# Two graph layers: edge-weighted messages, normalised update, then gated recurrent update

A Trainium2 kernel in raw Bass, and a series of changes to it. Each change is traced through the code, then its result is given.

The kernel runs explicit instruction streams on the engines and orders them with named semaphores. A preparation phase counts edges per block of 128 nodes: the vector engine builds one-hots, the tensor engine sums them, and the scalar engine counts destinations with `ACT.Sign` sums into `below`. The 212500 edges are then handled as 208 groups of 1024, whose messages are scattered to `msgs` by indirect DMA and summed block by block into `acc_a`. After an update and normalisation the rows go to `x1d`, are gathered again per edge, summed into `acc_b` and `acc_a`, and pass through a gated recurrent update to `out`. During preparation `acc_a` and `acc_b` are cut up as scratch, so semaphore waits also protect those shared bytes.

## The inputs

The reference program's inputs, by name, type and shape:

~~~text
x: float32 [12500, 128]
src: int32 [212500]
dst: int32 [212500]
edge_attr_8: float32 [212500, 8]
edge_weight1: float32 [212500, 1]
L0_gnn_W1: float32 [8, 128]
L0_gnn_b1: float32 [128]
L0_gnn_W2: float32 [128, 128]
L0_gnn_b2: float32 [128]
L0_gnn_Wself: float32 [128, 128]
L0_gnn_bself: float32 [128]
L0_gnn_Wcat: float32 [256, 128]
L0_gnn_bcat: float32 [128]
L1_gnn_W_in: float32 [128, 128]
L1_gnn_b_in: float32 [128]
L1_gnn_W_out: float32 [128, 128]
L1_gnn_b_out: float32 [128]
L1_gnn_w_ih: float32 [384, 256]
L1_gnn_w_hh: float32 [384, 128]
L1_gnn_b_ih: float32 [384]
L1_gnn_b_hh: float32 [384]
~~~

## The kernel

This version passes the check below. Parts that the changes do not touch are left out, as marked.

~~~python
import concourse.bass as bass
from concourse import mybir
from concourse.alu_op_type import AluOpType as ALU
from contextlib import ExitStack
N, E, D, A = 12500, 212500, 128, 8
P = 128
TG = 8
GE = TG * P
NG = -(-E // GE)
NG += NG % 2
EP = NG * GE
T = NG * TG
NB = -(-N // P)
NPAD = NB * P
NBP = NB + 1
PAD = NPAD
NQ = 104
QE = EP // NQ
QG = QE // GE
RW = 136
U0, U1 = 2 * P, P
NS = 32
V0 = -(-(E // U0 + NB) // NS) * NS
V1 = -(-(E // U1 + NB) // NS) * NS
CW = D + 1
SB = 7
EPS = 1e-5
FORCE_GENERAL = 0
SHOW = 1
class Steps:
    def __init__(self, eng, sem):
        self.eng, self.sem, self.n, self.it, self.per = eng, sem, 0, None, 0
    def loop(self, it, per):
        self.it, self.per, self.first = it, per, self.n
    def end(self, trips):
        assert self.n - self.first == self.per, (self.n - self.first, self.per)
        self.n, self.it = self.first + trips * self.per, None
    def value(self):
        return self.n if self.it is None else self.it * self.per + self.n
    def wait(self):
        self.eng.wait_ge(self.sem, self.value())
    def mark(self, ins):
        ins.then_inc(self.sem, 1)
        self.n += 1
    def link(self, ins):
        self.mark(ins)
        self.wait()
def need(eng, sem, value):
    if not isinstance(value, int) or value > 0:
        eng.wait_ge(sem, value)
def hold(pool, sem, value):
    if not isinstance(value, int) or value > 0:
        pool.wait_ge(sem, value)
        pool.nop(nofuse=True)
def gnn_kernel(nc, x, src, dst, edge_attr, W1, b1, W2, b2, Wself, bself, Wcat, bcat,
               W_in, b_in, W_out, b_out, w_ih, w_hh, b_ih, b_hh, out):
    f32, i32, bf16 = mybir.dt.float32, mybir.dt.int32, mybir.dt.bfloat16
    ACT, AX = mybir.ActivationFunctionType, mybir.AxisListType
    def dram(name, shape, dt):
        return nc.dram_tensor(name, shape, dt, kind="Internal").ap()
# ... lines 61 to 69 left out
    with ctx:
        def sb(name, shape, dt=f32):
            return ctx.enter_context(nc.sbuf_tensor(name, shape, dt))
        def sem(name):
            return ctx.enter_context(nc.semaphore(name))
# ... lines 75 to 109 left out
        ARENA = 11264
        arena = sb("arena", [P, ARENA])
        def cutter(whole, size):
            at = [0]
            def cut(n, dt=f32):
                words = n if dt != bf16 else -(-n // 2)
                got = whole[:, at[0]:at[0] + words]
                at[0] += words
                assert at[0] <= size, (at[0], size)
                return got if dt == f32 else got.bitcast(dt)
            return cut
# ... lines 121 to 156 left out
        ident_b = cut(P, bf16)
        rcnt = cut(NB).rearrange("p (n o) -> p n o", o=1)
        cut = cutter(arena, ARENA)
        grow = cut(NS * CW).rearrange("p (s c) -> p s c", s=NS)
        edge2 = cut(NS * 2).rearrange("p (s c) -> p s c", s=NS)
        oh1 = cut(2 * TG * P).rearrange("p (b s n) -> p b s n", b=2, s=TG)
        cut = cutter(acc_a, NBP * CW)
        dst_n = cut(QE, i32)
        src_n = cut(QE, i32)
        next_n = cut(QE, i32)
        tmp_n = cut(QE)
        tile_p = cut(GE, i32)
        signs = acc_a[:, 4 * QE + GE:5 * QE + GE].bitcast(bf16).rearrange("p (b e) -> p b e", b=2)
        rows_n = cut(QG * 3 * GE, bf16).rearrange("p (g r e) -> p g r e", g=QG, r=3)
        below = cut(2 * (NBP + 1))
        cut = cutter(acc_b, NBP * CW)
        base3d = acc_b[0:NBP, 0:T * 3 // 2].bitcast(bf16).rearrange("k (t c) -> k t c", c=3)
        onek_d = acc_b[:, T * 3 // 2:T * 3 // 2 + TG * NBP].bitcast(bf16).rearrange("p (s j k) -> p s j k", s=2, j=TG)
        pair_n = cut(QE * 2).rearrange("p (e c) -> p e c", c=2)
        src_p = cut(T, i32)
        blk_d = src_p[:, 0:T // 2].bitcast(bf16)
        dst_p = cut(T, i32)
        hist_s = cut(T)
        hist_d = cut(T)
        brow = cut(7 * D)
# ... lines 182 to 208 left out
        bank = [ctx.enter_context(nc.psum_tensor(f"bank{i}", [P, 512], f32)) for i in range(8)]
# ... lines 210 to 228 left out
        LAST = E - (NG - 1) * GE
        LP, LJ = LAST // TG, LAST % TG
        NLAST = E - (NQ - 1) * QE
        N_EDGES = 2 * (2 + (LJ > 0)) + 6
        PASSES = [(U0, V0, blk0, 0), (U1, V1, blk1s, 2), (U1, V1, blk1d, 4)]
        IT0, IT1, ITU = V0 // NS, V1 // NS, NB // (2 * SB)
        HCHUNK = 512
        def registers(eng, name, n):
            return [eng.alloc_register(f"{name}{i}") for i in range(n)]
        def load_table(eng, regs, row, v, top):
            eng.load(regs, vtab[row:row + 1, bass.ds(v, len(regs))])
            return [eng.snap(r, min_val=0, max_val=top) for r in regs]
        @block.sync
        def _(sp):
            sp.wait_ge(s["pads"], 5)
            for to, of in ((src_p, src), (dst_p, dst)):
                v = to.rearrange("p (g j) -> p g j", j=TG)
                sp.dma_start(v[:, 0:NG - 1, :], of[0:(NG - 1) * GE].rearrange("(g p j) -> p g j", p=P, j=TG)).then_inc(s["edges_in"], 16)
                sp.dma_start(v[0:LP, NG - 1, :], of[(NG - 1) * GE:(NG - 1) * GE + LP * TG].rearrange("(p j) -> p j", j=TG)).then_inc(s["edges_in"], 16)
                if LJ:
                    sp.dma_start(v[LP:LP + 1, NG - 1, 0:LJ], of[E - LJ:E].rearrange("(p j) -> p j", p=1)).then_inc(s["edges_in"], 16)
            for to, of, shift in ((src_n, src, 0), (dst_n, dst, 0), (next_n, dst, 1)):
                sp.dma_start(to[0:NQ - 1, :], of[shift:shift + (NQ - 1) * QE].rearrange("(q e) -> q e", e=QE)).then_inc(s["edges_in"], 16)
                sp.dma_start(to[NQ - 1:NQ, 0:NLAST - shift], of[(NQ - 1) * QE + shift:E].rearrange("(q e) -> q e", q=1)).then_inc(s["edges_in"], 16)
            sp.dma_start(xwin[0:N, :].rearrange("(a b) d -> a (b d)", a=100), x.rearrange("(a b) d -> a (b d)", a=100)).then_inc(s["xcopy"], 16)
            sp.wait_ge(s["pool_const"], 1)
# ... lines 255 to 258 left out
            sp.wait_ge(s["prep_out"], 1)
            sp.dma_start(rows3.rearrange("(q g) r e -> q (g r e)", g=QG), rows_n[0:NQ].rearrange("q g r e -> q (g r e)")).then_inc(s["lotab_out"], 16)
            sp.dma_start(winrow.rearrange("(q c) -> q c", c=QG * TG), lorow_i[0:NQ].rearrange("q g j -> q (g j)")).then_inc(s["lotab_out"], 16)
            sp.dma_start(dlist.rearrange("(q e) c -> q (e c)", e=QE), pair_n[0:NQ].rearrange("q e c -> q (e c)")).then_inc(s["lotab_out"], 16)
            sp.wait_ge(s["dve_weights"], 2)
            for c in range(3):
# ... lines 265 to 277 left out
            with sp.If(unsorted):
                with sp.Fori(0, NG) as g:
                    sp.wait_ge(s["slow_pool"], g + 1)
                    sp.dma_start(rowsb[:, 0, 0, :], rows3[bass.ds(g, 1), 2, :].to_broadcast([P, GE])).then_inc(s["slow_in"], 16)
                    sp.dma_start(drow, dlist[bass.ds(g * GE, GE), :].rearrange("(p j) c -> p j c", j=TG)).then_inc(s["slow_in"], 16)
            regs = registers(sp, "sp_win", 2 * TG)
# ... lines 284 to 307 left out
                    def window(j, done):
                        r = sp.snap(regs[b * TG + j], min_val=0, max_val=NPAD + EP - P)
                        sp.dma_start(win[:, b, j, :], xwin[bass.ds(r, P), :]).then_inc(done, 16)
# ... lines 311 to 326 left out
            def row_loads(it):
                offs = load_table(sp, regs0, 0, it * NS, EP - U0)
                for k in range(0, NS, 2):
                    need(sp, s["sum0_ready"], it * NS + k - S0 + 1)
                    sp.dma_start(mtile[:, k % S0, :, :], msgs[bass.ds(offs[k], U0), :].rearrange("(p i) c -> p i c", i=2)).then_inc(mtile_in[k % S0 // 4], 16)
# ... lines 332 to 335 left out
            def update_in(it):
                for h in range(2):
                    c = 2 * it + h
                    need(sp, s["u_added"], (c - 1) * SB)
                    sp.dma_start(ustage[:, h, 0], xwin[bass.ds(c * (SB * P), SB * P), :].rearrange("(n p) d -> p n d", p=P)).then_inc(x_staged[h], 16)
                    sp.dma_start(ustage[:, h, 1], sum_rows[:, bass.ds(c * SB, SB), :]).then_inc(x_staged[h], 16)
            sp.wait_ge(s["add0_done"], V0)
            update_in(0)
            with sp.Fori(1, ITU) as it:
                update_in(it)
            with sp.Fori(0, NB // SB) as c:
                sp.wait_ge(s["u_store"], c * SB + SB)
                sp.dma_start(x1d[bass.ds(c * (SB * P), SB * P), :].rearrange("(n p) d -> p n d", p=P),
                             sum_rows[:, bass.ds(c * SB, SB), :]).then_inc(s["x1_out"], 16)
            sp.wait_ge(s["x1_out"], 16 * (NB // SB))
            sp.wait_ge(s["aux_split"], 1)
            for c in range(3):
# ... lines 353 to 358 left out
                def edge2_loads(it):
                    offs = load_table(sp, regs1, row, it * NS, EP - U1)
                    for q in range(4):
                        need(sp, s["sum1_ready"], first + it * 4 + q - 3)
                        for k in range(TG):
                            of = msgs[bass.ds(offs[q * TG + k], U1), D:D + 2] if half == 0 else dlist[bass.ds(offs[q * TG + k], U1), :]
                            sp.dma_start(edge2[:, q * TG + k, :], of).then_inc(edge2_in[q], 16)
# ... lines 366 to 369 left out
            def gru_in(it):
                for h in range(2):
                    c = 2 * it + h
                    need(sp, s["g_out"], (c - 1) * SB)
                    for k in range(2):
                        sp.dma_start(gstage[:, h, k], mean_rows[k][:, bass.ds(c * SB, SB), 0:D]).then_inc(h_staged[h], 16)
                    sp.dma_start(gstage[:, h, 2], x1d[bass.ds(c * (SB * P), SB * P), :].rearrange("(n p) d -> p n d", p=P)).then_inc(h_staged[h], 16)
            sp.wait_ge(s["g_mean"], 2)
            gru_in(0)
# ... lines 379 to 381 left out
            with sp.Fori(0, NB // SB - 1) as c:
                sp.wait_ge(s["y_ready"], c * SB + SB)
                sp.dma_start(out[bass.ds(c * (SB * P), SB * P), :].rearrange("(n p) d -> p n d", p=P),
                             y_rows[:, bass.ds(c * SB, SB), 0:D]).then_inc(s["out_done"], 16)
            sp.wait_ge(s["y_ready"], NB)
            at, full = NB - SB, N // P
            sp.dma_start(out[at * P:full * P, :].rearrange("(n p) d -> p n d", p=P), y_rows[:, at:full, 0:D]).then_inc(s["out_done"], 16)
            sp.dma_start(out[full * P:N, :], y_rows[0:N - full * P, full, 0:D]).then_inc(s["out_done"], 16)
            sp.wait_ge(s["out_done"], 16 * (NB // SB + 1))
        @block.gpsimd
        def _(pool):
# ... lines 393 to 417 left out
            with pool.If(wide):
                with pool.Fori(0, NG) as g:
# ... lines 420 to 423 left out
                    hold(pool, s["slow_step"], g * (16 * (TG + 1)) + 16 * TG)
                    pool.dma_start(xwin[bass.ds(g * GE + NPAD, GE), :].rearrange("(j p) d -> p j d", p=P), win[:, 0, :, :]).then_inc(s["slow_step"], 16)
                    hold(pool, s["slow_step"], g * (16 * (TG + 1)) + 16 * (TG + 1))
            unsorted = pool.value_load(flag_i[0:1, 1:2], min_val=0, max_val=1)
            with pool.If(unsorted):
                with pool.Fori(0, NG) as g:
# ... lines 430 to 434 left out
                    pool.sem_inc(s["slow_pool"], 1)
                pool.dma_start(dlist.rearrange("(q e) c -> q (e c)", e=QE), dtmp.rearrange("(q e) c -> q (e c)", e=QE)).then_inc(s["list_copied"], 16)
                hold(pool, s["list_copied"], 16)
            pool.sem_inc(s["window_ready"], 1)
            pool.sem_inc(s["dst_sorted"], 1)
            def scatters(it):
                for b in range(2):
                    g = 2 * it + b
                    hold(pool, s["pos_ready"], g + 1)
                    hold(pool, s["key_ready"], 2 * g + 2)
                    hold(pool, s["msg_ready"], 2 * g + 2)
                    for j in range(TG):
                        pool.indirect_dma_start(msgs, bass.IndirectOffsetOnAxis(ap=pos[:, b, j:j + 1], axis=0), mrow[:, b, j, :], None).then_inc(scattered[b], 16)
            with pool.Fori(0, NG // 2) as it:
                scatters(it)
            pool.wait_ge(s["x1_out"], 16 * (NB // SB))
            hold(pool, s["grow_ones"], 1)
            for half in range(2):
                with pool.Fori(0, IT1) as it:
                    for q in range(4):
                        hold(pool, edge2_in[q], 16 * TG * (it + half * IT1 + 1))
                        for k in range(TG):
                            sl = q * TG + k
                            pool.indirect_dma_start(grow[:, sl, 0:D], None, x1d, bass.IndirectOffsetOnAxis(ap=edge2[:, sl, 1:2].bitcast(i32), axis=0)).then_inc(gathered[q], 16)
        @block.scalar
        def _(act):
            act.wait_ge(s["limits"], 1)
            act.wait_ge(s["edges_in"], 16 * N_EDGES)
            act.wait_ge(s["pads"], 5)
            def edges_below(c):
                for k in range(4):
                    n = c * 4 + k
                    need(act, s["edges_below"], n - 1)
                    act.nop(nofuse=True)
                    nc.scalar.activation(signs[0:NQ, k % 2, :], dst_n[0:NQ, :], ACT.Sign, bias=below[0:NQ, bass.ds(n + (NBP + 1), 1)],
                                         accum_out=below[0:NQ, bass.ds(n, 1)]).then_inc(s["edges_below"], 1)
            edges_below(0)
            with act.Fori(1, (NBP + 1) // 4) as c:
                edges_below(c)
            def histogram(hist, first, counted, done):
                act.wait_ge(counted, NG)
                for c in range(0, T, HCHUNK):
                    w = min(HCHUNK, T - c)
                    last = nc.scalar.activation(hist[0:NBP, c:c + w], bank[first + c // HCHUNK][0:NBP, 0:w], ACT.Copy)
                    last.then_inc(done, 1)
            histogram(hist_s, 0, s["counted"], s["hist_ready"])
            def copy_out(i, to, of):
                act.wait_ge(s["pe_weights"], i)
                nc.scalar.activation(to, of, ACT.Copy).then_inc(s["act_weights"], 1)
            copy_out(1, wself_t[:, :], bank[0][:, 0:D])
            for d in range(2):
# ... lines 486 to 497 left out
            def hidden(g):
                act.wait_ge(s["attr_tr"], g + 1)
                need(act, s["h_ready"], 2 * g)
                nc.scalar.activation(attr_t[0:TG * A, :], bank[7][0:TG * A, 0:P], ACT.Copy).then_inc(s["attr_sb"], 1)
                for h in range(2):
                    act.wait_ge(s["h_ready"], 2 * g + h + 1)
                    need(act, s["w_ready"], 2 * g + h - 1)
                    nc.scalar.activation(ht[:, h, :], bank[h][:, :], ACT.Silu, bias=b1c[:, 0:1]).then_inc(s["silu_done"], 1)
            def edge_group(it, last=False):
                for b in range(2):
# ... lines 508 to 529 left out
            def row_loads(it):
                offs = load_table(act, regs0, 0, it * NS, EP - U0)
                for k in range(1, NS, 2):
                    need(act, s["sum0_ready"], it * NS + k - S0 + 1)
                    act.dma_start(mtile[:, k % S0, :, :], msgs[bass.ds(offs[k], U0), :].rearrange("(p i) c -> p i c", i=2)).then_inc(mtile_in[k % S0 // 4], 16)
# ... lines 535 to 537 left out
            def update(it):
                for i in range(2 * SB):
                    nb = 2 * SB * it + i
                    act.wait_ge(s["x_t"], nb + 1)
                    need(act, s["u_ready"], nb - 1)
                    nc.scalar.activation(uxt[:, i % 2, :], bank[i % 2][:, 0:2 * P], ACT.Copy).then_inc(s["xt_sb"], 1)
# ... lines 544 to 546 left out
            def root(ready, done):
                act.wait_ge(ready, 1)
                nc.scalar.activation(deviation[:, :], deviation[:, :], ACT.Sqrt).then_inc(done, 1)
# ... lines 550 to 572 left out
        def _(dve):
# ... lines 574 to 577 left out
            for t in (src_n, dst_n, next_n):
                v.memset(t[96:NQ, :], PAD).then_inc(s["pads"], 1)
            v.memset(w1pad[:, :, :], 0.0).then_inc(s["dve_weights"], 1)
            dve.wait_ge(s["pool_const"], 9)
# ... lines 582 to 584 left out
            st.link(v.tensor_copy(iota_k[:, :], iota_v[:, 0:NBP]))
            st.mark(v.tensor_scalar(below[:, NBP + 1:2 * (NBP + 1)], iota_v[:, 0:NBP + 1], -float(P), 0.5, ALU.mult, ALU.add))
            st.wait()
            dve.sem_inc(s["limits"], 1)
            dve.wait_ge(s["edges_in"], 16 * N_EDGES)
            st.mark(v.tensor_copy(src_key[:, :], src_p))
            st.link(v.tensor_scalar(dst_idx[:, :], dst_p, float(N - 1), None, ALU.min))
            st.mark(v.tensor_scalar(src_p, src_p, 7, None, ALU.logical_shift_right))
            st.link(v.tensor_scalar(dst_p, dst_p, 7, None, ALU.logical_shift_right))
            st.link(v.tensor_copy(blk_s, src_p))
            st.link(v.tensor_copy(blk_d, dst_p))
            def onehots(it):
                for b in range(4):
                    g = 4 * it + b
                    need(dve, s["counted"], g - 3)
                    for j in range(TG):
                        last = v.tensor_scalar(onek[:, b, j, :], iota_k[:, :], blk_s[:, bass.ds(g * TG + j, 1)], None, ALU.is_equal)
                    last.then_inc(s["blocks_ready"], 1)
            onehots(0)
            with dve.Fori(1, NG // 4) as it:
                onehots(it)
            Q = slice(0, NQ)
            pair_i = pair_n.bitcast(i32)
            st.mark(v.tensor_copy(pair_n[Q, :, 0], dst_n[Q, :]))
            st.mark(v.tensor_scalar(pair_i[Q, :, 1], src_n[Q, :], float(N - 1), None, ALU.min))
            st.link(v.tensor_tensor(tmp_n[Q, :], next_n[Q, :], dst_n[Q, :], ALU.is_lt))
            st.link(v.tensor_reduce(viol[Q, 1:2], tmp_n[Q, :], AX.X, ALU.add))
            dw = tmp_n.rearrange("p (g e) -> p g e", g=QG)
            st.link(v.tensor_scalar(tmp_n[Q, :], dst_n[Q, :], float(N - 1), None, ALU.min))
            st.mark(v.tensor_reduce(lohi[Q, 0, :], dw[Q], AX.X, ALU.min))
            st.link(v.tensor_reduce(lohi[Q, 1, :], dw[Q], AX.X, ALU.max))
            st.link(v.tensor_scalar(lohi[Q, 0, :], lohi[Q, 0, :], float(N - P), None, ALU.min))
            st.link(v.tensor_tensor(lohi[Q, 2, :], lohi[Q, 1, :], lohi[Q, 0, :], ALU.subtract))
            st.link(v.tensor_scalar(lohi[Q, 3, :], lohi[Q, 2, :], float(P), None, ALU.is_ge))
            st.link(v.tensor_reduce(viol[Q, 0:1], lohi[Q, 3, :], AX.X, ALU.add))
            dve.sem_inc(s["flags_sum"], 1)
            dve.wait_ge(s["edges_below"], NBP + 1)
            st.mark(v.tensor_scalar(src_n[Q, :], src_n[Q, :], 7, None, ALU.logical_shift_right))
            st.link(v.tensor_scalar(dst_n[Q, :], dst_n[Q, :], 7, None, ALU.logical_shift_right))
            st.mark(v.tensor_copy(rows_n[Q, :, 0, :], src_n[Q, :].rearrange("p (g e) -> p g e", g=QG)))
            st.mark(v.tensor_copy(rows_n[Q, :, 2, :], dst_n[Q, :].rearrange("p (g e) -> p g e", g=QG)))
            lo_b = lohi[Q, 0, :].rearrange("p (g o) -> p g o", o=1)
            st.link(v.tensor_tensor(dw[Q], dw[Q], lo_b.to_broadcast([NQ, QG, GE]), ALU.subtract))
            dve.wait_ge(s["flag_pe"], 1)
            st.link(v.tensor_scalar(flag_f[:, :], bank[1][:, 0:2], -1.0 if FORCE_GENERAL else 0.5, None, ALU.is_gt))
            st.link(v.tensor_copy(flag_i[:, :], flag_f[:, :]))
            dve.sem_inc(s["flag_ready"], 1)
            nx = next_n.bitcast(f32).rearrange("p (g e) -> p g e", g=QG)
            for g in range(QG):
# ... lines 634 to 653 left out
            def running(stp, hist, a, b):
                cur, other = hist[0:NBP, :], a
                d = 1
                while d < T:
                    stp.mark(v.tensor_copy(other[:, 0:d], cur[:, 0:d]))
                    stp.link(v.tensor_tensor(other[:, d:T], cur[:, d:T], cur[:, 0:T - d], ALU.add))
                    cur, other = other, (b if other is a else a)
                    d *= 2
                return cur, other
            def first_places(stp, hist, total, spare, start, to):
                stp.link(v.tensor_tensor(spare, total, hist[0:NBP, :], ALU.subtract))
                whole = total.bitcast(i32)
                stp.link(v.tensor_scalar(whole, spare, start, None, ALU.add))
                digit = spare.bitcast(i32)
                for c in range(3):
                    stp.link(v.tensor_scalar(digit, whole, 7 * c, 127, ALU.logical_shift_right, ALU.bitwise_and))
                    stp.link(v.tensor_copy(to[:, :, c], digit))
            dve.wait_ge(s["hist_ready"], -(-T // HCHUNK))
            dve.wait_ge(s["lotab_out"], 48)
            dve.wait_ge(s["xcopy"], 32)
            sa, sb_ = sumt[0:NBP, :], sumt2[0:NBP, :]
            total, spare = running(st, hist_s, sa, sb_)
            st.link(v.tensor_copy(kcol[0:NBP, 0:1], total[:, T - 1:T]))
            dve.sem_inc(s["start_in"], 1)
            dve.wait_ge(s["start_sum"], 1)
            st.mark(v.tensor_copy(kcol[0:NBP, 2:3], bank[0][0:NBP, 0:1]))
            st.link(v.tensor_scalar(kcol[0:NBP, 8:10], bank[0][0:NBP, 3:5], -0.5, float(EP // 2), ALU.mult, ALU.add))
            st.mark(v.tensor_copy(kcol[0:NBP, 3:4], kcol[0:NBP, 8:9]))
            st.link(v.tensor_tensor(kcol[0:NBP, 1:2], kcol[0:NBP, 9:10], kcol[0:NBP, 8:9], ALU.subtract))
            first_places(st, hist_s, total, spare, kcol[0:NBP, 2:3], base3)
            for i, (U, V, blk, row) in enumerate(PASSES):
                k = 1 if row == 4 else 0
                cnt, start = kcol[0:NB, k:k + 1], kcol[0:NB, 2 + k:3 + k]
                nv, vfirst, vend, co = (kcol[0:NB, c:c + 1] for c in (4, 5, 6, 7))
                st.link(v.tensor_scalar(kcol_i[0:NB, 0:1], cnt, float(U - 1), None, ALU.add))
                st.link(v.tensor_scalar(kcol_i[0:NB, 1:2], kcol_i[0:NB, 0:1], U.bit_length() - 1, None, ALU.logical_shift_right))
                st.link(v.tensor_copy(nv, kcol_i[0:NB, 1:2]))
                dve.sem_inc(s["start_in"], 1)
                dve.wait_ge(s["start_sum"], 2 + i)
                st.link(v.tensor_copy(vfirst, bank[0][0:NB, 2:3]))
                st.link(v.tensor_tensor(vend, vfirst, nv, ALU.add))
# ... lines 695 to 700 left out
                for c in range(0, V, HCHUNK):
                    w = min(HCHUNK, V - c)
                    dve.wait_ge(s["tables_sum"], sum(-(-p[1] // HCHUNK) for p in PASSES[:i]) + c // HCHUNK + 1)
                    st.mark(v.tensor_scalar(blk[:, c:c + w], bank[c // HCHUNK][:, 0:w], float(P), None, ALU.mult))
                    if i and c == 0:
# ... lines 706 to 712 left out
            def ranks(sums_sem, sums_at, done_sem):
                for h in range(2):
                    dve.wait_ge(sums_sem, sums_at + h)
                    for k in range(4):
                        j = 4 * h + k
                        last = v.tensor_tensor_reduce(out=junk[:, j, :], in0=bank[6][:, k * P:(k + 1) * P], in1=earlier[:, :], scale=1.0,
                                                      scalar=0.0, op0=ALU.mult, op1=ALU.add, accum_out=rank[:, j:j + 1])
                    last.then_inc(done_sem, 1)
            def places(stp, b, done_sem, done_at):
                stp.link(v.scalar_tensor_tensor(posf[:, 0, :], digits[:, :, 1], float(P), digits[:, :, 0], ALU.mult, ALU.add))
                stp.link(v.scalar_tensor_tensor(posf[:, 1, :], digits[:, :, 2], float(P * P), posf[:, 0, :], ALU.mult, ALU.add))
                dve.wait_ge(done_sem, done_at)
                return v.tensor_tensor(pos[:, b, :], posf[:, 1, :], rank, ALU.add)
            with dve.If(unsorted):
                ss = Steps(dve, s["slow_rank"])
                def onehots_d(it):
                    for b in range(2):
                        g = 2 * it + b
                        need(dve, s["slow_counted"], g - 1)
                        v.tensor_tensor(onek_d[:, b, :, :], blk_d[:, bass.ds(g * TG, TG)].rearrange("p (j o) -> p j o", o=1).to_broadcast([P, TG, NBP]),
                                        iota_k[:, :].rearrange("p (o k) -> p o k", o=1).to_broadcast([P, TG, NBP]), ALU.is_equal).then_inc(s["slow_blocks"], 1)
                onehots_d(0)
                with dve.Fori(1, NG // 2) as it:
                    onehots_d(it)
                dve.wait_ge(s["slow_hist"], -(-T // HCHUNK))
                tot, spr = running(ss, hist_d, sa, sb_)
                first_places(ss, hist_d, tot, spr, kcol[0:NBP, 3:4], base3d)
                dve.sem_inc(s["slow_pool"], 1)
                per = 4
                with dve.Fori(0, NG) as g:
                    ss.loop(g, per)
                    dve.wait_ge(s["slow_in"], g * 32 + 32)
                    v.tensor_scalar(oht[:, 0, :, :], rowsb[:, 0, 0, :].rearrange("p (e j) -> p j e", j=TG), iota_c[:, :], None, ALU.is_equal).then_inc(s["slow_oht"], 1)
                    ranks(s["slow_sums"], g * 2 + 1, s["slow_own"])
                    ss.link(v.tensor_copy(digits.rearrange("p j c -> p (j c)"), bank[7][:, P:P + 3 * TG]))
                    ss.mark(places(ss, 0, s["slow_own"], g * 2 + 2))
                    ss.wait()
# ... lines 750 to 758 left out
            def onehots_of(it, b):
                g = 2 * it + b
                dve.wait_ge(rows_in[b], it * 16 + 16)
                need(dve, s["sums_ready"], 2 * g - 2)
                v.tensor_scalar(oht[:, b, :, :], rowsb[:, b, 0, :].rearrange("p (e j) -> p j e", j=TG), iota_c[:, :], None, ALU.is_equal).then_inc(s["oht_ready"], 1)
                need(dve, s["xj_ready"], 2 * g)
                v.tensor_scalar(wsel, rowsb[:, b, 1, :].rearrange("p (e j) -> p j e", j=TG), iota_c[:, :], None, ALU.is_equal).then_inc(s["wsel_ready"], 1)
            def edge_group(it, last=False):
                for b in range(2):
# ... lines 768 to 777 left out
                    for h in range(2):
                        dve.wait_ge(s["w_ready"], 2 * g + h + 1)
                        dve.wait_ge(s["xj_sb"], 2 * g + h + 1)
                        v.tensor_tensor(mrow[:, b, 4 * h:4 * h + 4, 0:D], bank[2 + h][:, :].rearrange("p (j d) -> p j d", j=4),
                                        xjs[:, h, :].rearrange("p (j d) -> p j d", j=4), ALU.mult).then_inc(s["msg_ready"], 1)
            onehots_of(0, 0)
            ls.loop(0, 4)
# ... lines 785 to 796 left out
            def sums0(it):
                dve.load(regs, blk0[0:1, bass.ds(it * NS, NS)])
                at = [dve.snap(r, min_val=0, max_val=NB * D) for r in regs]
                for q in range(NS // 4 + 1):
                    if q < NS // 4:
                        some = slice(4 * q % S0, 4 * q % S0 + 4)
                        dve.wait_ge(mtile_in[q % (S0 // 4)], (it * (NS // S0) + 4 * q // S0) * 64 + 64)
                        v.tensor_tensor(local[:, q % 2], mtile[:, some, :, D], blk0[:, bass.ds(it * NS + 4 * q, 4)].rearrange("p (s o) -> p s o", o=1).to_broadcast([P, 4, 2]), ALU.subtract).then_inc(s["local_ready"], 1)
                        dve.wait_ge(s["local_ready"], it * (NS // 4) + q + 1)
                    for k in range(4):
                        if q < NS // 4:
                            v.tensor_tensor(oh0[:, (4 * q + k) % S0], iota_row[:, :].rearrange("p (o n) -> p o n", o=1).to_broadcast([P, 2, P]),
                                            local[:, q % 2, k, :].rearrange("p (i o) -> p i o", o=1).to_broadcast([P, 2, P]), ALU.is_equal).then_inc(s["oh0_ready"], 1)
                        if q:
                            n = 4 * (q - 1) + k
                            dve.wait_ge(s["sum0_ready"], it * NS + n + 1)
                            need(dve, s["add0_done"], it * NS + n)
                            a = acc_a[:, bass.ds(at[n], D)]
                            v.tensor_tensor(a, a, bank[n % 8][:, 0:D], ALU.add).then_inc(s["add0_done"], 1)
            sums0(0)
            with dve.Fori(1, IT0) as it:
                sums0(it)
            def moments(nb, slot, y, row_ready, stat_sem):
                dve.wait_ge(row_ready, nb + 1)
                dve.nop(nofuse=True)
                v.bn_stats(slot, y).then_inc(stat_sem, 1)
            def mean_variance(it, i, slot, stat_sem, kept_sem, done_sem):
                nb = 2 * SB * it + i
                if i == 0:
                    need(dve, kept_sem, it)
                dve.wait_ge(stat_sem, nb + 1)
                dve.nop(nofuse=True)
                v.bn_aggr(some_mv[:, i, :], slot).then_inc(done_sem, 1)
            def keep_moments(it, done_sem, kept_sem):
                dve.wait_ge(done_sem, 2 * SB * it + 2 * SB)
                dve.nop(nofuse=True)
                v.tensor_copy(mean_var[:, bass.ds(2 * SB * it, 2 * SB), :], some_mv[:, :, :]).then_inc(kept_sem, 1)
            def normalized(stp, acc, width, ready, done, out_ready):
                stp.link(v.tensor_scalar(deviation[:, :], mean_var[:, :, 1], EPS, None, ALU.add))
                dve.sem_inc(ready, 1)
                dve.wait_ge(done, 1)
                stp.link(v.reciprocal(deviation[:, :], deviation[:, :]))
                with dve.Fori(0, ITU) as it:
                    for i in range(2 * SB):
                        nb = 2 * SB * it + i
                        y = acc[:, bass.ds(nb * width, D)]
                        v.tensor_scalar(y, y, mean_var[:, bass.ds(nb, 1), 0], deviation[:, bass.ds(nb, 1)], ALU.subtract, ALU.mult).then_inc(out_ready, 1)
            def update(it):
                for i in range(2 * SB + 2):
# ... lines 846 to 865 left out
            dve.wait_ge(s["aux_in"], 16 * 9)
            dve.wait_ge(s["x1_out"], 16 * (NB // SB))
            v.memset(grow[:, :, D:CW], 1.0).then_inc(s["grow_ones"], 1)
            us.mark(v.memset(aux9[:, :, :, 2], 1.0))
            us.mark(v.tensor_copy(ident_b[:, :], ident[:, :]))
            us.mark(v.memset(acc_b[:, :], 0.0))
            us.link(v.memset(acc_a[:, :], 0.0))
            for half, (row, blk, acc) in enumerate(((3, blk1s, acc_b), (5, blk1d, acc_a))):
                v0 = half * V1
                def sums1(it):
                    at = load_table(dve, regs, row, it * NS, NB * CW)
                    first = half * V1 // TG + it * 4
                    def onehots1(q):
                        dve.wait_ge(edge2_in[q], 16 * TG * (it + half * IT1 + 1))
                        need(dve, s["sum1_ready"], first + q - 1)
                        for k in range(TG):
                            last = v.tensor_scalar(oh1[:, q % 2, k, :], iota_row[:, :], blk[:, bass.ds(it * NS + q * TG + k, 1)], edge2[:, q * TG + k, 0:1], ALU.add, ALU.is_equal)
                        last.then_inc(s["oh1_ready"], 1)
                    onehots1(0)
                    for q in range(4):
# ... lines 886 to 888 left out
                        for k in range(TG):
                            need(dve, s["add1_done"], v0 + it * NS + q * TG + k)
                            a = acc[:, bass.ds(at[q * TG + k], CW)]
                            v.tensor_tensor(a, a, bank[q % 2 * 4 + k // 2][:, (k % 2) * 256:(k % 2) * 256 + CW], ALU.add).then_inc(s["add1_done"], 1)
                sums1(0)
                with dve.Fori(1, IT1) as it:
# ... lines 895 to 903 left out
            def gru(it):
                for i in range(2 * SB + 4):
                    if i < 2 * SB:
                        nb, k = 2 * SB * it + i, i % SB
                        dve.wait_ge(s["g_gate"], nb + 1)
                        v.tensor_tensor(gates[:, k, 2 * D:3 * D], gates[:, k, 0:D], bank[1 + k][:, 3 * D:4 * D], ALU.mult).then_inc(s["g_mult"], 1)
                        v.scalar_tensor_tensor(keep[:, k, :], gates[:, k, D:2 * D], 1.0, gstage[:, i // SB, 2, k, :], ALU.add, ALU.mult).then_inc(s["g_kept"], 1)
                        dve.wait_ge(s["g_mult"], nb + 1)
                        v.tensor_tensor(gates[:, k, 2 * D:3 * D], gates[:, k, 2 * D:3 * D], bank[1 + k][:, 0:D], ALU.add).then_inc(s["g_cand"], 1)
                    if 2 <= i < 2 * SB + 2:
                        nb, k = 2 * SB * it + i - 2, (i - 2) % SB
                        dve.wait_ge(s["g_tanh"], nb + 1)
                        v.scalar_tensor_tensor(gates[:, k, 0:D], gates[:, k, D:2 * D], 1.0, gates[:, k, 2 * D:3 * D], ALU.subtract, ALU.mult).then_inc(s["g_part"], 1)
                    if 3 <= i < 2 * SB + 3:
                        nb = 2 * SB * it + i - 3
                        moments(nb, gstats[:, i - 3, :], acc_b[:, bass.ds(nb * CW, D)], s["g_out"], s["g_stats"])
                    if 2 <= i < 2 * SB + 2:
                        nb, k = 2 * SB * it + i - 2, (i - 2) % SB
                        dve.wait_ge(s["g_kept"], nb + 1)
                        dve.wait_ge(s["g_part"], nb + 1)
                        v.tensor_tensor(acc_b[:, bass.ds(nb * CW, D)], keep[:, k, :], gates[:, k, 0:D], ALU.subtract).then_inc(s["g_out"], 1)
                    if i >= 4:
                        mean_variance(it, i - 4, gstats[:, i - 4, :], s["g_stats"], s["g_mv"], s["g_moments"])
# ... lines 927 to 934 left out
        def _(pe):
# ... lines 936 to 947 left out
            counts(0, onek, 4, s["blocks_ready"], s["counted"])
            pe.wait_ge(s["hist_ready"], -(-T // HCHUNK))
            pe.wait_ge(s["weights_in"], 16 * 16)
            pe.wait_ge(s["pool_const"], 5)
# ... lines 952 to 958 left out
            last.then_inc(s["pe_weights"], 1)
            pe.wait_ge(s["act_weights"], 3)
            mm(bank[1][:, 0:D], wself_t[:, :], wtop[:, :], start=True, stop=True).then_inc(s["pe_weights"], 1)
            mm(bank[5][:, 0:3 * D], win_n[:, :], wih_t[:, 0, :], start=True, stop=True).then_inc(s["pe_weights"], 1)
            mm(bank[6][:, 0:3 * D], wout_n[:, :], wih_t[:, 1, :], start=True, stop=True).then_inc(s["pe_weights"], 1)
            mm(bank[2][0:1, 3 * D:4 * D], cols[:, 0:1], wtop[:, :], start=True, stop=True).then_inc(s["pe_weights"], 1)
            mm(bank[7][0:1, 0:3 * D], cols[:, 1:2], wih_t[:, 0, :], start=True, stop=True)
            mm(bank[0][0:1, 0:3 * D], cols[:, 2:3], wih_t[:, 1, :], start=True, stop=True).then_inc(s["pe_weights"], 1)
            pe.wait_ge(s["act_weights"], 8)
            pe.wait_ge(s["flags_sum"], 1)
            mm(bank[1][:, 0:2], ones[0:NQ, :], viol[0:NQ, :], start=True, stop=True).then_inc(s["flag_pe"], 1)
            pe.wait_ge(s["start_in"], 1)
            pe.wait_ge(s["edges_below"], NBP + 1)
            for k in range(2):
                mm(bank[0][0:NBP, 3 + k:4 + k], below[0:NQ, k:k + NBP], ones[0:NQ, 0:1], start=True, stop=True)
            mm(bank[0][0:NBP, 0:1], tri[0:NBP, 0:NBP], kcol[0:NBP, 0:1], start=True, stop=True).then_inc(s["start_sum"], 1)
            for i, (U, V, _, row) in enumerate(PASSES):
                pe.wait_ge(s["start_in"], 2 * i + 2)
                if i:
                    pe.wait_ge(s["tables_read"], i)
                mm(bank[0][0:NB, 2:3], tri[0:NB, 0:NB], kcol[0:NB, 4:5], start=True, stop=True).then_inc(s["start_sum"], 1)
                pe.wait_ge(s["start_in"], 2 * i + 3)
                for c in range(0, V, HCHUNK):
                    w = min(HCHUNK, V - c)
                    mm(bank[c // HCHUNK][:, 0:w], ones[0:NB, :], ge_end[0:NB, c:c + w], start=True, stop=True)
                    mm(bank[4 + c // HCHUNK][:, 0:w], coef[0:NB, :], ge_start[0:NB, c:c + w], start=True, stop=True).then_inc(s["tables_sum"], 1)
            pe.wait_ge(s["tables_read"], 3)
            def tile_sums(h, onehot):
                for k in range(4):
                    j = 4 * h + k
                    last = mm(bank[6][:, k * P:(k + 1) * P], onehot[0:NBP, j, :], onehot[0:NBP, j, :], start=True, stop=True)
                return last
            def first_of(onehot, base, g):
                for j in range(TG):
                    last = mm(bank[7][:, P + 3 * j:P + 3 * j + 3], onehot[0:NBP, j, :],
                              base[:, bass.ds(g * TG + j, 1), :].rearrange("k t c -> k (t c)"), start=True, stop=True)
                return last
            pe.wait_ge(s["flag_ready"], 1)
            unsorted = pe.value_load(flag_i[0:1, 1:2], min_val=0, max_val=1)
            with pe.If(unsorted):
                counts(4, onek_d, 2, s["slow_blocks"], s["slow_counted"])
                pe.wait_ge(s["slow_hist"], -(-T // HCHUNK))
                with pe.Fori(0, NG) as g:
                    pe.wait_ge(s["slow_oht"], g + 1)
# ... lines 1003 to 1006 left out
            def attributes(it, b):
                g = 2 * it + b
                pe.wait_ge(attr_in[b], it * 16 + 16)
                need(pe, s["digits_read"], g)
                pe.nop(nofuse=True)
                tr(bank[7][0:TG * A, 0:P], attr[:, b, :], ident[:, :]).then_inc(s["attr_tr"], 1)
            def hidden(g, h):
                if h == 0:
                    pe.wait_ge(s["attr_sb"], g + 1)
                need(pe, s["silu_done"], 2 * g + h - 1)
                for k in range(4):
                    last = mm(bank[h][:, k * P:(k + 1) * P], w1pad[:, 4 * h + k, :], attr_t[0:TG * A, :], start=True, stop=True)
                last.then_inc(s["h_ready"], 1)
            def weights(g, h):
                pe.wait_ge(s["silu_done"], 2 * g + h + 1)
                need(pe, s["msg_ready"], 2 * g + h - 1)
                for k in range(4):
                    o = bank[2 + h][:, k * P:(k + 1) * P]
                    mm(o, ht[:, h, k * P:(k + 1) * P], w2s[:, :], start=True, stop=False)
                    last = mm(o, ones_b[0:3, :], b2s[:, :], start=False, stop=True)
                last.then_inc(s["w_ready"], 1)
# ... lines 1028 to 1065 left out
            def sums0(it):
                for k in range(NS):
                    pe.wait_ge(s["oh0_ready"], it * NS + k + 1)
                    need(pe, s["add0_done"], it * NS + k - 7)
                    for i in range(2):
                        last = mm(bank[k % 8][:, 0:D], oh0[:, k % S0, i, :], mtile[:, k % S0, i, 0:D], start=(i == 0), stop=(i == 1))
                    last.then_inc(s["sum0_ready"], 1)
# ... lines 1073 to 1100 left out
                def sums1(it):
                    for q in range(4):
                        pe.wait_ge(s["oh1_ready"], half * V1 // TG + it * 4 + q + 1)
                        pe.wait_ge(gathered[q], 16 * TG * (it + half * IT1 + 1))
                        need(pe, s["add1_done"], half * V1 + it * NS + (q - 1) * TG)
                        for k in range(TG):
                            last = mm(bank[q % 2 * 4 + k // 2][:, (k % 2) * 256:(k % 2) * 256 + CW], oh1[:, q % 2, k, :], grow[:, q * TG + k, :], start=True, stop=True)
                        last.then_inc(s["sum1_ready"], 1)
# ... lines 1109 to 1134 left out
_INS = ['x', 'src', 'dst', 'edge_attr_8', 'L0_gnn_W1', 'L0_gnn_b1', 'L0_gnn_W2', 'L0_gnn_b2', 'L0_gnn_Wself', 'L0_gnn_bself',
        'L0_gnn_Wcat', 'L0_gnn_bcat', 'L1_gnn_W_in', 'L1_gnn_b_in', 'L1_gnn_W_out', 'L1_gnn_b_out', 'L1_gnn_w_ih', 'L1_gnn_w_hh',
        'L1_gnn_b_ih', 'L1_gnn_b_hh']
def kernel(**inputs):
# ... lines 1139 to 1144 left out
    for name in _INS:
        a = _np.ascontiguousarray(inputs[name])
        arrays[f"in_{name}_dram"] = a
        args.append(nc.dram_tensor(f"in_{name}_dram", a.shape, _mybir.dt.from_np(a.dtype), kind="ExternalInput").ap())
    out = nc.dram_tensor("out_0_dram", (N, D), _mybir.dt.float32, kind="ExternalOutput").ap()
# ... lines 1150 to 1152 left out
~~~

## The check

Each version is built for the chip and then run in the instruction-level simulator with its race detector on. The run must end, and the outputs must be finite and agree with the reference within bounds. A version can fail by a data race (a PSUM bank conflict among them), a semaphore race, a deadlock, NaN or inf, wrong values, a read of memory that it has not written, or a refusal by the build. The simulator fills memory that was never written with NaN and refuses most reads of bytes that still belong to an earlier tile.

## Change 1, to the kernel above

~~~diff
--- before.py
+++ after.py
@@ -618,7 +618,7 @@
             st.link(v.tensor_scalar(lohi[Q, 3, :], lohi[Q, 2, :], float(P), None, ALU.is_ge))
             st.link(v.tensor_reduce(viol[Q, 0:1], lohi[Q, 3, :], AX.X, ALU.add))
             dve.sem_inc(s["flags_sum"], 1)
-            dve.wait_ge(s["edges_below"], NBP + 1)
+            dve.wait_ge(s["edges_below"], (NBP + 1) // 4)
             st.mark(v.tensor_scalar(src_n[Q, :], src_n[Q, :], 7, None, ALU.logical_shift_right))
             st.link(v.tensor_scalar(dst_n[Q, :], dst_n[Q, :], 7, None, ALU.logical_shift_right))
             st.mark(v.tensor_copy(rows_n[Q, :, 0, :], src_n[Q, :].rearrange("p (g e) -> p g e", g=QG)))
~~~

The change lowers the count of `edges_below` for which the vector engine waits before it shifts `src_n` and `dst_n` in place, from `NBP + 1` to `(NBP + 1) // 4`. Two things are to be checked: whether every `ACT.Sign` activation has read `dst_n` before the shift rewrites it, and whether every write to `signs` has finished before `rows_n`, which shares its bytes, is filled.

Each activation ends in `.then_inc(s["edges_below"], 1)`. `edges_below(0)` issues four of them and `act.Fori(1, (NBP + 1) // 4)` issues 24 times four. With `NBP` at 99 that is 100 increments, while the changed wait passes at 25. Every activation reads all of `dst_n[0:NQ, :]`, so at a count of 25 up to 75 of those reads are still to come.

The vector engine then shifts `src_n`, which the activations do not read, and issues `v.tensor_scalar(dst_n[Q, :], dst_n[Q, :], 7, None, ALU.logical_shift_right)`. No further wait on the scalar engine stands between. `dst_n` is rewritten under the remaining reads, which is a data race, and the later sums would compare block numbers with node limits.

`signs` is words 9216 to 11264 of `acc_a`, and `rows_n` is words 9216 to 12288. The copies into `rows_n` rest on the same count of 25, so they race with later writes to `signs` as well. They follow the `st.link` of the shift, so the write to `dst_n` is met first.

Verdict: it fails with a data race.

Result: the version failed with a data race.

~~~text
RaceCondition: Single-core race (core 0)
WRITE(acc_a) without proper synchronization with prior op READ(acc_a) which is Activation instruction #100, but this WRITE is only synchronized with Activation instructions through #25.
Prior Instruction I-2825 : ACT Activation out=[dt.bfloat16@acc_a_set+20480:[[25542, 104], [1, 2048]], dt.float32@acc_a_set:R[Activation_tmp_2823][[12771, 104], [1, 1]]] in=[dt.int32@acc_a_set:[[12771, 104], [1, 2048]], dt.float32@acc_a_set:R[Activation_tmp_2817][[12771, 104], [1, 1]], 1, 0] func=ActivationFunctionType.Sign  update:S[edges_below]++1
[cut]
~~~

## Change 2, to the kernel above

~~~diff
--- before.py
+++ after.py
@@ -166,7 +166,7 @@
         next_n = cut(QE, i32)
         tmp_n = cut(QE)
         tile_p = cut(GE, i32)
-        signs = acc_a[:, 4 * QE + GE:5 * QE + GE].bitcast(bf16).rearrange("p (b e) -> p b e", b=2)
+        signs = acc_a[:, 3 * QE + QE + GE:3 * QE + QE + GE + QE // 2].bitcast(bf16)
         rows_n = cut(QG * 3 * GE, bf16).rearrange("p (g r e) -> p g r e", g=QG, r=3)
         below = cut(2 * (NBP + 1))
         cut = cutter(acc_b, NBP * CW)
@@ -461,16 +461,11 @@
             act.wait_ge(s["limits"], 1)
             act.wait_ge(s["edges_in"], 16 * N_EDGES)
             act.wait_ge(s["pads"], 5)
-            def edges_below(c):
+            with act.Fori(0, (NBP + 1) // 4) as c:
                 for k in range(4):
-                    n = c * 4 + k
-                    need(act, s["edges_below"], n - 1)
-                    act.nop(nofuse=True)
-                    nc.scalar.activation(signs[0:NQ, k % 2, :], dst_n[0:NQ, :], ACT.Sign, bias=below[0:NQ, bass.ds(n + (NBP + 1), 1)],
-                                         accum_out=below[0:NQ, bass.ds(n, 1)]).then_inc(s["edges_below"], 1)
-            edges_below(0)
-            with act.Fori(1, (NBP + 1) // 4) as c:
-                edges_below(c)
+                    last = nc.scalar.activation(signs[0:NQ, :], dst_n[0:NQ, :], ACT.Sign, bias=below[0:NQ, bass.ds(c * 4 + (k + NBP + 1), 1)],
+                                                accum_out=below[0:NQ, bass.ds(c * 4 + k, 1)])
+                last.then_inc(s["edges_below"], 1)
             def histogram(hist, first, counted, done):
                 act.wait_ge(counted, NG)
                 for c in range(0, T, HCHUNK):
@@ -618,7 +613,7 @@
             st.link(v.tensor_scalar(lohi[Q, 3, :], lohi[Q, 2, :], float(P), None, ALU.is_ge))
             st.link(v.tensor_reduce(viol[Q, 0:1], lohi[Q, 3, :], AX.X, ALU.add))
             dve.sem_inc(s["flags_sum"], 1)
-            dve.wait_ge(s["edges_below"], NBP + 1)
+            dve.wait_ge(s["edges_below"], (NBP + 1) // 4)
             st.mark(v.tensor_scalar(src_n[Q, :], src_n[Q, :], 7, None, ALU.logical_shift_right))
             st.link(v.tensor_scalar(dst_n[Q, :], dst_n[Q, :], 7, None, ALU.logical_shift_right))
             st.mark(v.tensor_copy(rows_n[Q, :, 0, :], src_n[Q, :].rearrange("p (g e) -> p g e", g=QG)))
@@ -968,7 +963,7 @@
             pe.wait_ge(s["flags_sum"], 1)
             mm(bank[1][:, 0:2], ones[0:NQ, :], viol[0:NQ, :], start=True, stop=True).then_inc(s["flag_pe"], 1)
             pe.wait_ge(s["start_in"], 1)
-            pe.wait_ge(s["edges_below"], NBP + 1)
+            pe.wait_ge(s["edges_below"], (NBP + 1) // 4)
             for k in range(2):
                 mm(bank[0][0:NBP, 3 + k:4 + k], below[0:NQ, k:k + NBP], ones[0:NQ, 0:1], start=True, stop=True)
             mm(bank[0][0:NBP, 0:1], tri[0:NBP, 0:NBP], kcol[0:NBP, 0:1], start=True, stop=True).then_inc(s["start_sum"], 1)
~~~

The change makes `signs` a single buffer, drops the waits between the `ACT.Sign` activations, and raises `edges_below` once per four of them, with both waiters' counts lowered to match. Two things are to be checked: whether successive activations may write the same `signs` bytes with no wait between them, and whether each increment of `edges_below` covers all four activations' reads of `dst_n` and writes to `below`.

`signs` now spans words 9216 to 10240 of `acc_a`, and each activation writes all 2048 of its bf16 elements. The loop makes 25 trips of four activations, and no wait stands between one activation and the next. In the kernel above two slots alternate, and `need(act, s["edges_below"], n - 1)` shows that activation `n - 2`, the last writer of the slot, is done.

The Trainium skill's ScalarE page says that back-to-back ACTIVATEs overlap by about 93 ns, so a successor can start before its predecessor has finished. Two writes to the same `signs` bytes are then unordered, and the detector meets a data race inside the loop. No printed line reads `signs` back, since the sums leave through `accum_out` into separate columns of `below`, but the detector judges the writes all the same.

The increment sits on the fourth activation of a strict FIFO queue. Its 25 increments meet both waits of `(NBP + 1) // 4`, which is 25. Those waits are on other engines and order nothing among the activations themselves.

Verdict: it fails with a data race.

Result: the version failed with a data race.

~~~text
RaceCondition: Single-core race (core 0)
WRITE(acc_a) without proper synchronization with prior op WRITE(acc_a) which is Activation instruction #1, but this WRITE is only synchronized with Activation instructions through #0.
Prior Instruction I-2762 : ACT Activation out=[dt.bfloat16@acc_a_set+18432:[[25542, 104], [1, 2048]], dt.float32@acc_a_set:R[Activation_tmp_2760][[12771, 104], [1, 1]]] in=[dt.int32@acc_a_set:[[12771, 104], [1, 2048]], dt.float32@acc_a_set:R[Activation_tmp_2754][[12771, 104], [1, 1]], 1, 0] func=ActivationFunctionType.Sign 
[cut]
~~~

## Change 3, to the kernel above

~~~diff
--- before.py
+++ after.py
@@ -594,12 +594,12 @@
             st.link(v.tensor_copy(blk_s, src_p))
             st.link(v.tensor_copy(blk_d, dst_p))
             def onehots(it):
-                for b in range(4):
+                for b in range(0, 4, 2):
                     g = 4 * it + b
-                    need(dve, s["counted"], g - 3)
-                    for j in range(TG):
-                        last = v.tensor_scalar(onek[:, b, j, :], iota_k[:, :], blk_s[:, bass.ds(g * TG + j, 1)], None, ALU.is_equal)
-                    last.then_inc(s["blocks_ready"], 1)
+                    need(dve, s["counted"], g - 2)
+                    v.tensor_tensor(onek[:, b:b + 2, :, 0:NBP].rearrange("p s j k -> p (s j) k"),
+                                    blk_s[:, bass.ds(g * TG, 2 * TG)].rearrange("p (j o) -> p j o", o=1).to_broadcast([P, 2 * TG, NBP]),
+                                    iota_k[:, 0:NBP].rearrange("p (o k) -> p o k", o=1).to_broadcast([P, 2 * TG, NBP]), ALU.is_equal).then_inc(s["blocks_ready"], 2)
             onehots(0)
             with dve.Fori(1, NG // 4) as it:
                 onehots(it)
~~~

The change builds the `onek` one-hots of two groups with one broadcast `tensor_tensor`, which waits for `counted` at `g - 2` and raises `blocks_ready` by 2. Two things are to be checked: whether `counted` at `g - 2` shows that both `onek` slots about to be overwritten have been read, and whether the increment of 2 lets `counts` see each group only when its one-hots are complete.

`onek` has four slots, as `counts(0, onek, 4, s["blocks_ready"], s["counted"])` shows, and `histogram` waits for `counted` at `NG`, 208, one per group. With `b` 0 or 2 and `g = 4 * it + b`, the new instruction writes slots `b` and `b + 1`, last filled for groups `g - 4` and `g - 3`. Matmuls complete in program order, so `counted` at `g - 2` means that groups 0 to `g - 3` have been read, which covers both slots. In `onehots(0)` the values are -2 and 0, so `need` emits no wait, and all four slots are fresh.

The earlier instructions alone bring `blocks_ready` to `g`, so the tensor engine can reach `g - 2` without this instruction, and no circle forms. On completion the count goes from `g` to `g + 2`. Any threshold above `g` is thus met only when both groups are written.

The totals agree: 52 runs of `onehots` times two instructions times 2 is 208. Row `s * 8 + j` compares column `(g + s) * TG + j` of `blk_s` with `iota_k`, the same test per element.

Verdict: it passes the check.

Result: the version passed the check.
